# A change to a kernel

A Trainium2 kernel in raw Bass. Each change is traced through the code before it is run; then its result is given, and at the end why.

## The inputs

From the reference program:

~~~python
kernel_name = 'mk_decoder_preln_d2_seqx_r8_e20e03'
~~~

The reference program's inputs, by name, type and shape:

~~~text
x: float32 [64, 128, 128]
ctx_1024: float32 [64, 120, 128]
fside_BxS2_0: float32 [64, 120]
L0_attn_Wq: float32 [128, 128]
L0_attn_Wk: float32 [128, 128]
L0_attn_Wv: float32 [128, 128]
L0_attn_Wp: float32 [128, 128]
L0_attn_bp: float32 [128]
L0_xattn_Wq: float32 [128, 128]
L0_xattn_bq: float32 [128]
L0_xattn_Wk: float32 [128, 128]
L0_xattn_bk: float32 [128]
L0_xattn_Wv: float32 [128, 128]
L0_xattn_bv: float32 [128]
L0_xattn_Wo: float32 [128, 128]
L0_xattn_bo: float32 [128]
L0_ffn_Wm: float32 [128, 128]
L0_ffn_bm: float32 [128]
L0_ffn_expert_emb: float32 [16, 16]
L0_ffn_W1: float32 [16, 16, 64]
L0_ffn_b1: float32 [16, 64]
L0_ffn_W2: float32 [16, 64, 16]
L0_ffn_b2: float32 [16, 16]
L0_ffn_Wo: float32 [128, 128]
L0_ffn_bo: float32 [128]
L1_attn_wq: float32 [128, 128]
L1_attn_bq: float32 [128]
L1_attn_wk: float32 [128, 128]
L1_attn_bk: float32 [128]
L1_attn_wv: float32 [128, 128]
L1_attn_bv: float32 [128]
L1_attn_wo: float32 [128, 128]
L1_attn_bo: float32 [128]
L1_attn_rot_cos: float32 [512, 4]
L1_attn_rot_sin: float32 [512, 4]
L1_xattn_in_proj_weight: float32 [384, 128]
L1_xattn_in_proj_bias: float32 [384]
L1_xattn_out_proj_weight: float32 [128, 128]
L1_xattn_out_proj_bias: float32 [128]
L1_ffn_norm_scale: float32 [128]
L1_ffn_w_router: float32 [8, 128]
L1_ffn_w_up: float32 [8, 512, 128]
L1_ffn_w_down: float32 [8, 128, 256]
~~~

## The kernel

This version passes the check below. Parts that the changes do not touch are left out, as marked.

~~~python
import math
from contextlib import ExitStack
import concourse.bass as bass
from concourse import mybir
F32, F32R = mybir.dt.float32, mybir.dt.float32r
ACT = mybir.ActivationFunctionType
ALU = mybir.AluOpType
AX = mybir.AxisListType
BATCH, SEQ, EMB, CTX = 64, 128, 128, 120
HEADS, HD = 16, 8
G = 2
class Step:
# ... lines 13 to 24 left out
def need(eng, sem, value):
    if not isinstance(value, int) or value > 0:
        eng.wait_ge(sem, value)
class Semaphores:
# ... lines 29 to 31 left out
    def __call__(self, name):
        self.made.append(self.nc.alloc_semaphore(f"{self.tag}_{name}"))
# ... lines 34 to 41 left out
def attention_phase(nc, kind, tag, x_sb, const, stacks, dram):
    cross = kind in ("cross", "weighted")
    linear, scrambled, weighted = kind == "linear", kind == "scrambled", kind == "weighted"
# ... lines 45 to 59 left out
    ctx = ExitStack()
    with ctx:
        def sb(name, shape, dt=F32):
            return ctx.enter_context(nc.sbuf_tensor(f"{tag}_{name}", shape, dt))
        sem = Semaphores(nc, ctx, tag)
        def sem2(name):
            return [sem(f"{name}{r}") for r in range(2)]
        wq, wk, wv = sb("wq", [128, EMB]), sb("wk", [128, EMB]), sb("wv", [128, EMB])
# ... lines 68 to 80 left out
        if scrambled:
            vT, v_stack = sb("vT", [128, 2, qn]), sb("v_stack", [32, 4 * qn])
            k_placed, q_placed, v_placed = sb("k_placed", [128, 2, 4 * qn], F32R), sb("q_placed", [32, 2, 4 * qn], F32R), sb("v_placed", [32, 2, 4 * qn])
            rot, raw, raw_b = sb("rot", [128, 2, 4]), sb("raw", [128, 2, EMB]), sb("raw_b", [1, 2, EMB])
            rope_tmp, rot_b = sb("rope_tmp", [128, 2, 4, 16]), sb("rot_b", [1, 2, EMB])
            query_f, query_r, max_spread = sb("query_f", [128, 16], F32R), sb("query_r", [128, 8]), sb("max_spread", [128, 16 * G, 8], F32R)
# ... lines 87 to 93 left out
        weights_in, stats_done, mv_done = sem("weights_in"), sem("stats_done"), sem("mv_done")
# ... lines 95 to 109 left out
        if scrambled:
            max_spread_done, queries_made = sem("max_spread_done"), sem("queries_made")
# ... lines 112 to 114 left out
            rope_in, rope_mul, rope_add, rope_done = sem("rope_in"), sem("rope_mul"), sem("rope_add"), sem("rope_done")
# ... lines 116 to 141 left out
        n_weights = 8 if not linear else 5
        def pass_waits(eng):
            eng.sem_inc(passed[eng.engine], 1)
        with nc.Block() as block:
            @block.sync
            def _(sp):
# ... lines 148 to 152 left out
                if scrambled:
                    sp.dma_start(raw_b[:, 0, :], dram["bq"]).then_inc(weights_in, 16)
                    sp.dma_start(raw_b[:, 1, :], dram["bk"]).then_inc(weights_in, 16)
                    sp.dma_start(bv[:, 0:1], dram["bv"]).then_inc(weights_in, 16)
                    sp.dma_start(rot[:, 0, :], dram["cos"].broadcast_to([128, 4])).then_inc(rope_in, 16)
                    sp.dma_start(rot[:, 1, :], dram["sin"].broadcast_to([128, 4])).then_inc(rope_in, 16)
                    sp.wait_ge(rope_done, 1)
                    sp.dma_start(bq[:], rot_b[0:1, 0, :]).then_inc(rope_in, 16)
                    sp.dma_start(bk[:], rot_b[0:1, 1, :]).then_inc(rope_in, 16)
                elif not linear:
                    sp.dma_start(bq[:], dram["bq"]).then_inc(weights_in, 16)
                    sp.dma_start(bk[:], dram["bk"]).then_inc(weights_in, 16)
                    sp.dma_start(bv[:], dram["bv"].broadcast_to([128, EMB])).then_inc(weights_in, 16)
# ... lines 166 to 220 left out
            def _(pool):
                pool.wait_ge(weights_in, 16 * n_weights)
                def step(t):
# ... lines 224 to 227 left out
                    pool.tensor_tensor(x_sb[:, t.ds(G), :], x_sb[:, t.ds(G), :],
                                       bo[:].unsqueeze(1).broadcast_to([128, G, EMB]), ALU.add).then_inc(x_biased, 1)
# ... lines 230 to 254 left out
                    if not scrambled:
# ... lines 256 to 258 left out
                        if weighted:
                            a = const["abundance"][:keys, t.ds(G)].unsqueeze(2)
                            pool.tensor_tensor(v_sb[:keys, r], v_raw[:keys, r], a.broadcast_to([keys, G, EMB]), ALU.mult)
                            pool.tensor_tensor(den_w[:keys, r], const["ones"][:keys, 0:32].unsqueeze(1).broadcast_to([keys, G, 32]),
                                               a.broadcast_to([keys, G, 32]), ALU.mult).then_inc(v_ready, 1)
                        else:
                            pool.tensor_copy(v_sb[:keys, r], v_raw[:keys, r]).then_inc(v_ready, 1)
                run_steps(pool, step)
# ... lines 267 to 275 stand in the diff
                    act.wait_ge(logvar_done, s.count(1, 1))
                    need(act, xn_done, s.count(1, -1))
                    act.activation(rstd[:, s.ring, :], logvar[:, s.ring, :], ACT.Exp, scale=-0.5).then_inc(rstd_done, 1)
                def recip_of(s, b):
                    act.wait_ge(values_mm, s.count(8, 4 * b + 4))
                    need(act, recip_ready, s.count(2, b - 1))
                    act.activation(logden[:, b, :], den_ps[:], ACT.Ln, bias=const["eps_den" if linear else "zero"][:]).then_inc(logden_ready, 1)
# ... lines 283 to 285 left out
                def features(t):
                    for w, mm in enumerate((q_mm, k_mm)):
                        src = misc[(pos["q"] + w) % 2][:, 0:qn]
                        act.wait_ge(mm, t.count(1, 1))
                        need(act, feat_done, t.back(2).count(2, w + 1))
                        act.activation(feat[:, t.ring, w, 0, :], src, ACT.Exp)
                        act.activation(feat[:, t.ring, w, 1, :], src, ACT.Relu).then_inc(feat_act, 1)
                def high_parts(t):
                    r = t.ring
                    for w, (mm, hi, parts, bias, n) in enumerate(((q_mm, qhi_ready, q_parts, bq, qn), (k_mm, khi_ready, k_parts, bk, kn))):
                        src = misc[(pos["q"] + w) % 2][:, 0:n]
                        if linear:
                            act.wait_ge(feat_done, t.count(2, w + 1))
                            src = feat[:, r, w, 2, :]
# ... lines 300 to 305 left out
                        if scrambled:
# ... lines 307 to 309 left out
                        act.activation(parts[:, r, 0, :], src, ACT.Identity, bias=const["zero"][:] if linear else bias[:]).then_inc(hi, 1)
# ... lines 311 to 314 left out
                def group_q(t):
                    act.wait_ge(q_in[t.ring], t.half(16 * 4, 1))
# ... lines 317 to 322 stand in the diff
                    if live(t):
                        if cross:
# ... lines 325 to 330 left out
                        if scrambled:
# ... lines 332 to 336 left out
                    for slot in range(SLOTS):
# ... lines 338 to 354 left out
                        if slot == 9 and scrambled and live(t):
                            group_q(t)
# ... lines 357 to 385 stand in the diff
                    for b in range(G):
# ... lines 387 to 392 left out
                def normalise(s):
# ... lines 394 to 396 left out
                    for b in range(G):
                        last = dve.tensor_scalar(xn[:, s.ring, b, :], row_block(s, b), mv[:, s.ring, b, 0:1], rstd[:, s.ring, b:b + 1],
                                                 ALU.subtract, ALU.mult)
                    last.then_inc(xn_done, 1)
                def add_y(s, b):
                    dve.wait_ge(y_mm, s.count(2, b + 1))
                    dve.wait_ge(x_biased, s.count(1, 1))
                    dve.tensor_tensor(row_block(s, b), misc[pos[f"y{b}"] % 2][:, 0:EMB], row_block(s, b), ALU.add).then_inc(y_added, 1)
                def attend(s, b):
                    dve.wait_ge(recip_ready, s.count(2, b + 1))
                    need(dve, y_mm, s.count(2, b - 1))
                    def view(tile, order):
                        return tile.rearrange(f"p (j {order}) -> p j f r", j=4, f=16) if scrambled else tile
# ... lines 410 to 415 stand in the diff
                        need(dve, qlo_ready if w == 0 else klo_ready, t.count(1, -1))
                        dve.scalar_tensor_tensor(out=feat[:, t.ring, w, 2, :], in0=feat[:, t.ring, w, 0, :], scalar=1.0, in1=feat[:, t.ring, w, 1, :],
                                                 op0=ALU.min, op1=ALU.add).then_inc(feat_done, 1)
                def low_parts(t):
                    r = t.ring
                    for w, (hi, lo, parts, bias, n) in enumerate(((qhi_ready, qlo_ready, q_parts, bq, qn), (khi_ready, klo_ready, k_parts, bk, kn))):
                        dve.wait_ge(hi, t.count(1, 1))
                        if linear:
                            dve.tensor_tensor(parts[:, r, 1, :], feat[:, r, w, 2, :], parts[:, r, 0, :], ALU.subtract).then_inc(lo, 1)
                        else:
                            dve.scalar_tensor_tensor(out=parts[:, r, 1, :], in0=misc[(pos["q"] + w) % 2][:, 0:n], scalar=bias[:],
                                                     in1=parts[:, r, 0, :], op0=ALU.add, op1=ALU.subtract).then_inc(lo, 1)
                def take_values(t):
# ... lines 429 to 431 left out
                    if scrambled:
                        need(dve, v_in[r], t.half(16 * 4))
                        dve.tensor_scalar(vT[:, r, :], bank[:, 0:qn], bv[:, 0:1], None, ALU.add).then_inc(vT_ready, 1)
                    else:
                        src = bank[:keys, 0:G * EMB].rearrange("p (b e) -> p b e", b=G)
                        need(dve, v_ready, t.count(1, -1))
                        if linear:
                            dve.tensor_copy(v_raw[:keys, r], src).then_inc(vraw_ready, 1)
                        else:
                            dve.tensor_tensor(v_raw[:keys, r], src, bv[:keys].unsqueeze(1).broadcast_to([keys, G, EMB]), ALU.add).then_inc(vraw_ready, 1)
# ... lines 442 to 454 left out
                def maximum(B, n):
# ... lines 456 to 459 left out
                    dve.tensor_reduce(out=negmax[:, B.ring, :].rearrange("p (j q) -> p j q", j=4)[:, :, g * G + b],
                                      in_=score_ps[n % 2][:, 0:4 * keys].rearrange("p (j k) -> p j k", j=4),
                                      axis=AX.X, op=ALU.max, negate=True).then_inc(max_done, 1)
                def spread_maxima(B):
                    dve.wait_ge(max_done, B.count(8, 8))
                    dve.wait_ge(queries_made, 2)
                    need(dve, maxT_mm, B.count(1, 0))
                    dve.tensor_tensor(max_spread[:], negmax[:, B.ring, :].unsqueeze(2).broadcast_to([128, 16 * G, 8]),
                                      query_r[:].unsqueeze(1).broadcast_to([128, 16 * G, 8]), ALU.mult).then_inc(max_spread_done, 1)
                def mask(C, n):
                    dve.wait_ge(scoresT_mm, C.count(8, n + 1))
                    need(dve, values_mm, C.count(8, n - 7))
                    dve.tensor_tensor(probs[:, n, :].rearrange("p (j c) -> p j c", j=4), scoreT_ps[n % 2][:].rearrange("p (j c) -> p j c", j=4),
                                      const["causal"][:].unsqueeze(1).broadcast_to([128, 4, SEQ]), ALU.mult).then_inc(probs_ready, 1)
# ... lines 474 to 509 left out
            def _(pe):
                pe.wait_ge(weights_in, 16 * n_weights)
                if scrambled:
                    pe.wait_ge(rope_done, 1)
                rows = 96 if linear else 97
# ... lines 515 to 657 left out
class ExpertPhase:
    def __init__(self, nc, ctx, tag):
        self.nc, self.ctx, self.tag, self.steps_n = nc, ctx, tag, BATCH // GF
        self.sem = Semaphores(nc, ctx, tag)
    def sb(self, name, shape, dt=F32):
        return self.ctx.enter_context(self.nc.sbuf_tensor(f"{self.tag}_{name}", shape, dt))
# ... lines 664 to 674 left out
def experts_phase(nc, x_sb, const, ins):
    NH, NE, D, I = 8, 16, 16, 64
    with ExitStack() as ctx:
        ph = ExpertPhase(nc, ctx, "f0")
        sb, sem, live = ph.sb, ph.sem, ph.live
        wm, bm = sb("wm", [128, EMB]), sb("bm", [128, 1])
        emb = sb("emb", [128, NH * NE])
        w1_raw, w1_hi, w1 = sb("w1_raw", [96, NE * I]), sb("w1_hi", [96, NE * I], F32R), sb("w1", [96, NE * I], F32R)
        w2, b2 = sb("w2", [128, NE // 2, 32]), sb("b2", [128, 2])
        wo, bo = sb("wo", [128, EMB]), sb("bo", [128, EMB])
        spread = sb("spread", [128, 16, 128], F32R)
# ... lines 686 to 703 left out
        stack_free = sem("stack_free")
        stats_seen, loaded, zeroed, w1_split, prepared = sem("stats_seen"), sem("loaded"), sem("zeroed"), sem("w1_split"), sem("prepared")
        stats_done, mv_done, logvar_done, rstd_done, xn_done, x_biased = (sem(n) for n in (
            "stats_done", "mv_done", "logvar_done", "rstd_done", "xn_done", "x_biased"))
        xnT_mm, lnT_ready, h_mm, hT_ready, hhi_ready, hlo_ready = (sem(n) for n in (
            "xnT_mm", "lnT_ready", "h_mm", "hT_ready", "hhi_ready", "hlo_ready"))
        stacked = [sem(f"stacked{r}") for r in range(2)]
        logits_mm, shifted_ready, expd_ready, route_seq, first_ready, sum_ready = (sem(n) for n in (
            "logits_mm", "shifted_ready", "expd_ready", "route_seq", "first_ready", "sum_ready"))
        second_ready, pool_seq, chosen_ready, wT_mm, whi_ready, wT_ready = (sem(n) for n in (
            "second_ready", "pool_seq", "chosen_ready", "wT_mm", "whi_ready", "wT_ready"))
        hid_mm, act_ready, exp_mm, spread_mm, spread_ready, prod_ready, comb_mm, comb_ready, y_mm, y_added = (sem(n) for n in (
            "hid_mm", "act_ready", "exp_mm", "spread_mm", "spread_ready", "prod_ready", "comb_mm", "comb_ready", "y_mm", "y_added"))
        sums_done = sem("sums_done")
# ... lines 718 to 728 left out
        with nc.Block() as block:
            @block.sync
            def _(sp):
                for dst, name in ((wm, "wm"), (bm, "bm"), (emb, "emb"), (w2, "w2"), (b2, "b2"), (wo, "wo"), (gather, "gather")):
                    sp.dma_start(dst[:], ins[f"f0_{name}"]).then_inc(loaded, 16)
                sp.dma_start(bo[:], ins["f0_bo"].broadcast_to([128, EMB])).then_inc(loaded, 16)
                sp.dma_start(rank[:], ins["f0_rank"].broadcast_to([128, NE])).then_inc(loaded, 16)
                sp.wait_ge(zeroed, 3)
                for rep in range(3):
                    sp.dma_start(w1_raw[32 * rep:32 * rep + D, :], ins["f0_w1"]).then_inc(loaded, 16)
                for row in (D, 64 + D):
                    sp.dma_start(w1_raw[row:row + 1, :], ins["f0_b1"]).then_inc(loaded, 16)
                    for r in range(2):
                        sp.dma_start(raw_words(h_stack[r][row:row + 1, :, :]), const["ones"][0:NH * TOK // 128, :]).then_inc(loaded, 16)
                def step(t):
                    if live(t):
                        need(sp, hid_mm, t.back(1).count(64, 0))
                        sp.sem_inc(stack_free, 1)
                        sp.wait_ge(hlo_ready, t.count(1, 1))
                        for rep, part in enumerate((0, 1, 0)):
                            sp.dma_start(raw_words(h_stack[t.ring][32 * rep:32 * rep + D, :, :]), raw_words(h_parts[:, part, :])) \
                                .then_inc(stacked[t.ring], 16)
                ph.run_steps(sp, step)
            @block.gpsimd
            def _(pool):
                pool.memset(w1_raw[:], 0.0).then_inc(zeroed, 1)
                for r in range(2):
                    pool.memset(h_stack[r][:].bitcast(F32), 0.0).then_inc(zeroed, 1)
                pool.wait_ge(loaded, 16 * N_LOADS)
                pool.sem_inc(prepared, 1)
                def step(t):
                    if not live(t):
                        return
                    pool.wait_ge(hhi_ready, t.count(1, 1))
                    pool.wait_ge(hT_ready, t.count(1, 1))
                    need(pool, stacked[t.back(1).ring], (t.back(1).half(48, 1)) if not t.static or t.off > 0 else 0)
                    pool.tensor_tensor(h_parts[:, 1, :], hT[:], h_parts[:, 0, :], ALU.subtract).then_inc(hlo_ready, 1)
                    pool.wait_ge(route_seq, t.count(8, 7))
                    pool.tensor_tensor(grp(keyed[:]), grp(second[:]), rank[:].unsqueeze(1).broadcast_to([128, GF * NH, NE]), ALU.mult).then_inc(pool_seq, 1)
                    pool.wait_ge(second_ready, t.count(1, 1))
                    need(pool, wT_mm, t.count(1, 0))
                    pool.tensor_tensor(chosen[:], first[:], second[:], ALU.add).then_inc(pool_seq, 1)
                    pool.wait_ge(pool_seq, t.count(4, 2))
                    pool.wait_ge(expd_ready, t.count(1, 1))
                    pool.tensor_tensor(chosen[:], chosen[:], expd[:], ALU.mult).then_inc(pool_seq, 1)
                    pool.wait_ge(pool_seq, t.count(4, 3))
                    pool.wait_ge(sum_ready, t.count(1, 1))
                    pool.tensor_tensor(grp(chosen[:]), grp(chosen[:]), per_head(2), ALU.mult).then_inc(pool_seq, 1)
                    pool.wait_ge(xn_done, t.count(1, 1))
                    pool.tensor_tensor(x_sb[:, t.ds(GF), :], x_sb[:, t.ds(GF), :],
                                       bo[:].unsqueeze(1).broadcast_to([128, GF, EMB]), ALU.add).then_inc(x_biased, 1)
# ... lines 780 to 786 stand in the diff
                    act.wait_ge(logvar_done, s.count(1, 1))
# ... lines 788 to 793 stand in the diff
                        if live(t) and k == 2:
                            act.wait_ge(xnT_mm, t.count(1, 1))
                            act.activation(lnT[:], misc[:], ACT.Copy).then_inc(lnT_ready, 1)
                        if live(t) and k == 4:
                            act.wait_ge(h_mm, t.count(1, 1))
                            need(act, stacked[t.back(1).ring], (t.back(1).half(48, 1)) if not t.static or t.off > 0 else 0)
                            act.activation(h_parts[:, 0, :], misc[:], ACT.Identity, bias=bm[:]).then_inc(hhi_ready, 1)
                            act.activation(hT[:], misc[:], ACT.Identity, bias=bm[:]).then_inc(hT_ready, 1)
                        if k == 7 and (live(t) or live(t.back(-1))):
                            act.preload_act_table_set("natural_log_exp_and_others")
                            if live(t):
                                act.wait_ge(shifted_ready, t.count(1, 1))
                                act.activation(expd[:], shifted[:], ACT.Exp).then_inc(expd_ready, 1)
                            if live(t.back(-1)):
                                rstd_of(t.back(-1))
                            act.preload_act_table(ACT.Gelu)
                        if live(M):
                            for p in range(4):
                                n = 4 * k + p
                                act.wait_ge(hid_mm, M.count(64, n + 1))
                                if p == 0:
                                    need(act, exp_mm, M.count(64, n - 4))
                                act.activation(act_out_of(M, n), hid_bank(M, n)[:], ACT.Gelu).then_inc(act_ready, 1)
                        if live(t) and k == 15:
                            act.wait_ge(wT_mm, t.count(1, 1))
                            act.activation(wT[:, t.ring, 0, :], misc[:], ACT.Copy).then_inc(whi_ready, 1)
# ... lines 820 to 831 stand in the diff
                    for b in range(GF):
                        dve.bn_stats(stats[:, s.ring, b, :], row_block(s, b)).then_inc(stats_done, 1)
                    dve.wait_ge(stats_done, s.count(GF, GF))
                    dve.sem_inc(stats_seen, 1)
# ... lines 836 to 838 left out
                def normalise(s):
# ... lines 840 to 842 left out
                    for b in range(GF):
                        last = dve.tensor_scalar(xn[:, b, :], row_block(s, b), mv[:, s.ring, b, 0:1], rstd[:, s.ring, b:b + 1], ALU.subtract, ALU.mult)
# ... lines 845 to 850 stand in the diff
                    dve.wait_ge(route_seq, s.count(SEQ_N, n))
                def weigh(s, k):
# ... lines 853 to 855 left out
                    dve.scalar_tensor_tensor(out=prod[:, k % 2, :], in0=exp_ps[k % 2][:], scalar=b2[:, k % 2:k % 2 + 1], in1=spread_sb[:, k % 2, :],
                                             op0=ALU.add, op1=ALU.mult).then_inc(prod_ready, 1)
                def route(t, k):
                    ranks = rank[:].unsqueeze(1).broadcast_to([128, GF * NH, NE])
                    if k == 6:
                        dve.wait_ge(logits_mm, t.count(1, 1))
                        need(dve, pool_seq, t.count(4, 0))
                        link(dve.tensor_reduce(out=top[:, 0, :], in_=grp(misc[:]), axis=AX.X, op=ALU.max), t, 1)
                        dve.tensor_tensor(grp(shifted[:]), grp(misc[:]), per_head(0), ALU.subtract).then_inc(shifted_ready, 1)
                    if k == 7:
                        dve.wait_ge(shifted_ready, t.count(1, 1))
                        link(dve.scalar_tensor_tensor(out=grp(keyed[:]), in0=grp(shifted[:]), scalar=0.0, in1=ranks, op0=ALU.is_equal, op1=ALU.mult), t, 2)
# ... lines 868 to 880 left out
                    if k == 11:
                        dve.tensor_reduce(out=top[:, 1, :], in_=grp(expd[:]), axis=AX.X, op=ALU.add).then_inc(sums_done, 1)
                        dve.wait_ge(sums_done, t.count(1, 1))
                        dve.reciprocal(top[:, 2, :], top[:, 1, :]).then_inc(sum_ready, 1)
                def step(t):
                    M, O = t.back(1), t.back(2)
                    for k in range(16):
# ... lines 888 to 902 left out
                        if k == 8 and live(O):
# ... lines 904 to 906 left out
                            dve.tensor_tensor(xs, misc[:], xs, ALU.add).then_inc(y_added, 1)
                        if k == 13 and live(t.back(-1)):
                            normalise(t.back(-1))
                        if k == 15 and live(t):
                            dve.wait_ge(whi_ready, t.count(1, 1))
                            dve.tensor_tensor(wT[:, t.ring, 1, :], misc[:], wT[:, t.ring, 0, :], ALU.subtract).then_inc(wT_ready, 1)
                ph.run_steps(dve, step)
            @block.tensor
            def _(pe):
                pe.wait_ge(prepared, 2)
# ... lines 917 to 991 left out
def mixture_phase(nc, x_sb, const, ins):
    NE, HID = 8, 256
    with ExitStack() as ctx:
        ph = ExpertPhase(nc, ctx, "f1")
        sb, sem, live = ph.sb, ph.sem, ph.live
        w_raw, w_hi, w_lo = sb("w_raw", [128, NE * 2 * HID]), sb("w_hi", [128, NE * 2 * HID], F32R), sb("w_lo", [128, NE * 2 * HID], F32R)
        wd, wr, norm_scale = sb("wd", [128, NE, 2, EMB]), sb("wr", [128, NE]), sb("norm_scale", [128, 1])
        rank = sb("rank", [128, NE])
        eps_both = sb("eps_both", [128, 1])
# ... lines 1001 to 1007 left out
        top = sb("top", [128, 7, GF])
        silu, h = sb("silu", [128, 2, TOK]), sb("h", [128, 4, TOK])
        banks = [ctx.enter_context(nc.psum_tensor(f"f1_bank{n}", [128, 512], F32)) for n in range(7)]
        gate_ps, u_ps, y_ps, misc = banks[0:2], banks[2:4], banks[4:6], banks[6]
        stats_seen, loaded, prepared, w_split, rest_seq = sem("stats_seen"), sem("loaded"), sem("prepared"), sem("w_split"), sem("rest_seq")
        stats_done, mv_done, logvar_done, rstd_done, xn_done, xr_done, skip_added = (sem(n) for n in (
            "stats_done", "mv_done", "logvar_done", "rstd_done", "xn_done", "xr_done", "skip_added"))
        xr_transposed, xT_ready, xhi_ready, xlo_ready, logits_mm, route_seq, second_exp, weights_ready = (sem(n) for n in (
            "xr_transposed", "xT_ready", "xhi_ready", "xlo_ready", "logits_mm", "route_seq", "second_exp", "weights_ready"))
        gate_mm, u_mm, silu_ready, h_ready, down_mm, y_added = (sem(n) for n in (
# ... lines 1018 to 1020 left out
        def per_token(n):
            return top[:, n, :].unsqueeze(2).broadcast_to([128, GF, NE])
        with nc.Block() as block:
            @block.sync
            def _(sp):
                for dst, name in ((w_raw, "w_up"), (wd, "wd"), (wr, "wr"), (norm_scale, "norm_scale")):
                    sp.dma_start(dst[:], ins[f"f1_{name}"]).then_inc(loaded, 16)
                sp.dma_start(rank[:], ins["f1_rank"].broadcast_to([128, NE])).then_inc(loaded, 16)
            @block.gpsimd
            def _(pool):
                pool.memset(eps_both[:], 1e-5 * 1e-6).then_inc(prepared, 1)
                pool.wait_ge(loaded, 16 * 5)
                pool.sem_inc(prepared, 1)
                def step(t):
                    if live(t):
                        pool.wait_ge(xn_done, t.count(1, 1))
                        pool.wait_ge(xr_done, t.count(1, 1))
                        pool.tensor_tensor(x_sb[:, t.ds(GF), :], x_sb[:, t.ds(GF), :], xn[:], ALU.add).then_inc(skip_added, 1)
# ... lines 1039 to 1045 stand in the diff
                    act.activation(logvar[:, s.ring, 1, :], mv[:, s.ring, :, 1], ACT.Ln, bias=eps_both[:], scale=1.0 + 1e-6).then_inc(logvar_done, 1)
                    act.wait_ge(logvar_done, s.count(1, 1))
# ... lines 1048 to 1053 stand in the diff
                        if k == 1 and live(t):
                            act.wait_ge(xr_transposed, t.count(1, 1))
                            need(act, logits_mm, t.count(1, 0))
                            act.activation(x_hi[:, t.ring, :], misc[:], ACT.Identity, scale=norm_scale[:]).then_inc(xhi_ready, 1)
                            act.activation(xT[:], misc[:], ACT.Identity, scale=norm_scale[:]).then_inc(xT_ready, 1)
                        if k == 5 and (live(t) or live(t.back(-1))):
                            act.preload_act_table_set("natural_log_exp_and_others")
                            if live(t):
                                act.wait_ge(route_seq, t.count(8, 6))
                                act.activation(top[:, 4, :], top[:, 2, :], ACT.Exp).then_inc(second_exp, 1)
                            if live(t.back(-1)):
                                rstd_of(t.back(-1))
                            act.preload_act_table(ACT.Silu)
                        if live(M):
                            for n in (2 * k, 2 * k + 1):
                                act.wait_ge(gate_mm, M.count(16, n + 1))
                                need(act, h_ready, M.count(16, n - 1))
                                act.activation(silu[:, n % 2, :], gate_ps[n % 2][:], ACT.Silu).then_inc(silu_ready, 1)
# ... lines 1072 to 1081 stand in the diff
                    for b in range(GF):
                        dve.bn_stats(stats[:, s.ring, b, :], row_block(s, b)).then_inc(stats_done, 1)
                    dve.wait_ge(stats_done, s.count(GF, GF))
                    dve.sem_inc(stats_seen, 1)
# ... lines 1086 to 1088 left out
                def normalise(s):
# ... lines 1090 to 1093 left out
                    for dst, which, done in ((xr, 1, xr_done), (xn, 0, xn_done)):
                        for b in range(GF):
                            last = dve.tensor_scalar(dst[:, b, :], row_block(s, b), mv[:, s.ring, b, 0:1], rstd[:, s.ring, which, b:b + 1],
                                                     ALU.subtract, ALU.mult)
# ... lines 1098 to 1109 left out
                def choose_second(t):
                    dve.scalar_tensor_tensor(out=shifted[:], in0=first[:], scalar=-3.0e38, in1=shifted[:], op0=ALU.mult, op1=ALU.add).then_inc(rest_seq, 1)
                    dve.wait_ge(rest_seq, t.count(3, 1))
                    link(dve.tensor_reduce(out=top[:, 2, :], in_=grp(shifted[:]), axis=AX.X, op=ALU.max), t, 6)
                    dve.tensor_tensor(grp(second[:]), grp(shifted[:]), per_token(2), ALU.is_equal).then_inc(rest_seq, 1)
                    dve.wait_ge(rest_seq, t.count(3, 2))
                    dve.tensor_tensor(grp(keyed[:]), grp(second[:]), rank[:].unsqueeze(1).broadcast_to([128, GF, NE]), ALU.mult).then_inc(rest_seq, 1)
                    dve.wait_ge(rest_seq, t.count(3, 3))
                    link(dve.tensor_reduce(out=top[:, 3, :], in_=grp(keyed[:]), axis=AX.X, op=ALU.max), t, 7)
                    link(dve.tensor_tensor(grp(second[:]), grp(keyed[:]), per_token(3), ALU.is_equal), t, 8)
                def weigh_chosen(t):
                    dve.wait_ge(second_exp, t.count(1, 1))
                    dve.tensor_scalar(top[:, 5, :], top[:, 4, :], 1.0, None, ALU.add)
                    dve.tensor_tensor(grp(chosen[:]), grp(second[:]), per_token(4), ALU.mult).then_inc(weights_ready, 1)
                    dve.wait_ge(weights_ready, t.count(3, 1))
                    dve.reciprocal(top[:, 6, :], top[:, 5, :])
                    dve.tensor_tensor(chosen[:], chosen[:], first[:], ALU.add).then_inc(weights_ready, 1)
                    dve.wait_ge(weights_ready, t.count(3, 2))
# ... lines 1128 to 1133 stand in the diff
                        dve.wait_ge(weights_ready, s.count(3, 3))
                        dve.wait_ge(skip_added, s.count(1, 1))
                    else:
                        dve.wait_ge(y_added, s.count(NE, e))
                    for b in range(GF):
                        last = dve.scalar_tensor_tensor(out=row_block(s, b), in0=y_ps[e % 2][:, b * EMB:(b + 1) * EMB],
                                                        scalar=weights[:, s.ring, b * NE + e:b * NE + e + 1], in1=row_block(s, b),
                                                        op0=ALU.mult, op1=ALU.add)
                    last.then_inc(y_added, 1)
                def step(t):
                    M = t.back(1)
                    for k in range(NE):
                        for n in (2 * k, 2 * k + 1):
                            if live(M):
# ... lines 1148 to 1150 left out
                                dve.tensor_tensor(h[:, n % 4, :], u_ps[n % 2][:], silu[:, n % 2, :], ALU.mult).then_inc(h_ready, 1)
                        if k == 1 and live(t):
                            dve.wait_ge(xT_ready, t.count(1, 1))
                            dve.wait_ge(xhi_ready, t.count(1, 1))
                            dve.tensor_tensor(x_lo[:, t.ring, :], xT[:], x_hi[:, t.ring, :], ALU.subtract).then_inc(xlo_ready, 1)
# ... lines 1156 to 1166 left out
                        if live(s):
                            mix(s, e)
                ph.run_steps(dve, step)
            @block.tensor
            def _(pe):
                pe.wait_ge(prepared, 3)
                def up(ps, s, col):
                    x_h, x_l = x_hi[:, s.ring, :], x_lo[:, s.ring, :]
                    pe.matmul(ps[:], w_hi[:, col:col + 128], x_h, start=True, stop=False)
                    pe.matmul(ps[:], w_hi[:, col:col + 128], x_l, start=False, stop=False)
                    return pe.matmul(ps[:], w_lo[:, col:col + 128], x_h, start=False, stop=True)
# ... lines 1178 to 1240 left out
def setup_constants(nc, ctx, ins):
    def sb(name, shape, dt=F32):
        return ctx.enter_context(nc.sbuf_tensor(name, shape, dt))
    x_sb = sb("x_sb", [128, BATCH, EMB])
    const = {name: sb(f"const_{name}", shape) for name, shape in (
        ("ident", [128, 128]), ("ones", [128, 128]), ("causal", [128, 128]), ("eps_ln", [128, 1]), ("eps_den", [128, 1]),
        ("eps_rms", [128, 1]), ("zero", [128, 1]), ("abundance", [128, BATCH]))}
    made, loaded = ctx.enter_context(nc.semaphore("made")), ctx.enter_context(nc.semaphore("loaded"))
    with nc.Block() as block:
        @block.sync
        def _(sp):
            for part in range(4):
# ... lines 1253 to 1259 stand in the diff
            pool.memset(const["ones"][:], 1.0).then_inc(made, 1)
            pool.wait_ge(made, 2)
            pool.affine_select(out=const["ident"][:], in_=const["ident"][:], compare_op=ALU.not_equal, fill=1.0, base=0,
                               pattern=[[-1, 128]], channel_multiplier=1)
            pool.affine_select(out=const["causal"][:], in_=const["ones"][:], compare_op=ALU.is_ge, fill=0.0, base=0,
                               pattern=[[1, 128]], channel_multiplier=-1)
        @block.vector
# ... lines 1267 to 1274 stand in the diff
        "q_blocks": [sb(f"q_blocks{r}", [128, 4, 4 * G * SEQ]) for r in range(2)],
        "k_blocks": [sb(f"k_blocks{r}", [128, 4, 4 * G * SEQ]) for r in range(2)],
        "k_stack": [sb(f"k_stack{r}", [128, 4 * G * SEQ]) for r in range(2)],
        "q_hi": [sb(f"q_hi{r}", [128, 4 * G * SEQ]) for r in range(2)],
# ... lines 1279 to 1284 stand in the diff
                pool.memset(stacks["k_stack"][r][:].bitcast(F32), 0.0).then_inc(zeroed, 1)
                pool.memset(stacks["q_hi"][r][:].bitcast(F32), 0.0).then_inc(zeroed, 1)
                pool.memset(stacks["k_blocks"][r][:].bitcast(F32), 0.0).then_inc(zeroed, 1)
            pool.wait_ge(zeroed, 6)
            for r in range(2):
                pool.memset(stacks["k_stack"][r][96:97, :].bitcast(F32), 1.0)
        @block.vector
        def _(dve):
            for r in range(2):
                dve.memset(stacks["q_blocks"][r][:].bitcast(F32), 0.0)
# ... lines 1295 to 1305 stand in the diff
        attention_pair("stacks0", (("linear", "a0"), ("cross", "c0")))
        if "f0" in phases:
            experts_phase(nc, x_sb, const, ins)
        attention_pair("stacks1", (("scrambled", "a1"), ("weighted", "c1")))
        if "f1" in phases:
            mixture_phase(nc, x_sb, const, ins)
        stored = ctx.enter_context(nc.semaphore("stored"))
        with nc.Block() as block:
            @block.sync
            def _(sp):
                for part in range(4):
                    n = BATCH // 4
                    sp.dma_start(out[part * n:(part + 1) * n].rearrange("b s e -> s b e"), x_sb[:, part * n:(part + 1) * n, :]).then_inc(stored, 16)
                sp.wait_ge(stored, 64)
# ... lines 1320 to 1337 left out
    for tag, (wq, wk, wv, wo, bq, bk, bv, bo) in {
        "c0": [a[f"L0_xattn_{n}"] for n in ("Wq", "Wk", "Wv", "Wo", "bq", "bk", "bv", "bo")],
        "c1": [w[:128], w[128:256], w[256:], wo, b[:128], b[128:256], b[256:], bo],
    }.items():
# ... lines 1342 to 1362 left out
~~~

## The check

Each version is built for the chip and then run in the instruction-level simulator with its race detector on. The run must end, and the outputs must be finite and agree with the reference within bounds. A version can fail by a data race, a semaphore race, a deadlock, NaN or inf, wrong values, a read of memory that it has not written, or a refusal by the build. The simulator fills memory that was never written with NaN and refuses most reads of bytes that still belong to an earlier tile.

## Change 1, to the kernel above

~~~diff
--- before.py
+++ after.py
@@ -267,9 +267,6 @@
             @block.scalar
             def _(act):
                 act.preload_act_table_set("natural_log_exp_and_others")
-                act.wait_ge(weights_in, 16 * n_weights)
-                if scrambled:
-                    act.wait_ge(rope_in, 64)
                 def rstd_of(s):
                     act.wait_ge(mv_done, s.count(1, 1))
                     act.activation(logvar[:, s.ring, :], mv[:, s.ring, :, 1], ACT.Ln, bias=const["eps_ln"][:]).then_inc(logvar_done, 1)
@@ -317,6 +314,9 @@
                     need(act, scores_mm, t.back(1).count(8, 0))
                     act.activation(grouped(q_hi[t.ring][0:32, :]), placed(q_placed[:, t.ring, :]), ACT.Copy).then_inc(q_grouped, 1)
                 rstd_of(Step(0, 0))
+                act.wait_ge(weights_in, 16 * n_weights)
+                if scrambled:
+                    act.wait_ge(rope_in, 64)
                 def step(t):
                     C = t.back(2)
                     r = t.ring
@@ -357,29 +357,6 @@
                 run_steps(act, step)
             @block.vector
             def _(dve):
-                dve.wait_ge(weights_in, 16 * n_weights)
-                if scrambled:
-                    ident = const["ident"][:]
-                    dve.tensor_reduce(out=query_f[:], in_=ident.rearrange("p (f r) -> p f r", r=8), axis=AX.X, op=ALU.max).then_inc(queries_made, 1)
-                    dve.tensor_reduce(out=query_r[:], in_=ident.rearrange("p (f r) -> p r f", r=8), axis=AX.X, op=ALU.max).then_inc(queries_made, 1)
-                    dve.wait_ge(rope_in, 32)
-                    turns = 0
-                    for src, rows in ((raw, 128), (raw_b, 1)):
-                        for w in range(2):
-                            out = (wq, wk)[w][:] if rows == 128 else rot_b[:, w, :]
-                            pair = src[:, w, :].rearrange("p (i e f) -> p e i f", e=2, f=16)
-                            turned = out.rearrange("p (i e f) -> p e i f", e=2, f=16)
-                            cos, sin = (rot[0:rows, n, :].unsqueeze(2).broadcast_to([rows, 4, 16]) for n in range(2))
-                            for e, (p, q, op) in enumerate(((cos, sin, ALU.subtract), (sin, cos, ALU.add))):
-                                need(dve, rope_add, turns)
-                                dve.tensor_tensor(rope_tmp[0:rows, 0], pair[:, 0], p, ALU.mult).then_inc(rope_mul, 1)
-                                dve.tensor_tensor(rope_tmp[0:rows, 1], pair[:, 1], q, ALU.mult).then_inc(rope_mul, 1)
-                                turns += 1
-                                dve.wait_ge(rope_mul, 2 * turns)
-                                dve.tensor_tensor(turned[:, e], rope_tmp[0:rows, 0], rope_tmp[0:rows, 1], op).then_inc(rope_add, 1)
-                    dve.wait_ge(rope_add, turns)
-                    dve.sem_inc(rope_done, 1)
-                    dve.wait_ge(rope_in, 64)
                 def row_block(s, b):
                     return x_sb[:, s.ds1(G, b), :].rearrange("p a e -> p (a e)")
                 def stats_of(s):
@@ -410,6 +387,29 @@
                     dve.tensor_tensor(view(attended[:, b, :], "r f"), view(out_ps[:], "f r"), view(recip[:, b, :], "f r"), ALU.mult).then_inc(attended_ready, 1)
                 stats_of(Step(0, 0))
                 normalise(Step(0, 0))
+                dve.wait_ge(weights_in, 16 * n_weights)
+                if scrambled:
+                    ident = const["ident"][:]
+                    dve.tensor_reduce(out=query_f[:], in_=ident.rearrange("p (f r) -> p f r", r=8), axis=AX.X, op=ALU.max).then_inc(queries_made, 1)
+                    dve.tensor_reduce(out=query_r[:], in_=ident.rearrange("p (f r) -> p r f", r=8), axis=AX.X, op=ALU.max).then_inc(queries_made, 1)
+                    dve.wait_ge(rope_in, 32)
+                    turns = 0
+                    for src, rows in ((raw, 128), (raw_b, 1)):
+                        for w in range(2):
+                            out = (wq, wk)[w][:] if rows == 128 else rot_b[:, w, :]
+                            pair = src[:, w, :].rearrange("p (i e f) -> p e i f", e=2, f=16)
+                            turned = out.rearrange("p (i e f) -> p e i f", e=2, f=16)
+                            cos, sin = (rot[0:rows, n, :].unsqueeze(2).broadcast_to([rows, 4, 16]) for n in range(2))
+                            for e, (p, q, op) in enumerate(((cos, sin, ALU.subtract), (sin, cos, ALU.add))):
+                                need(dve, rope_add, turns)
+                                dve.tensor_tensor(rope_tmp[0:rows, 0], pair[:, 0], p, ALU.mult).then_inc(rope_mul, 1)
+                                dve.tensor_tensor(rope_tmp[0:rows, 1], pair[:, 1], q, ALU.mult).then_inc(rope_mul, 1)
+                                turns += 1
+                                dve.wait_ge(rope_mul, 2 * turns)
+                                dve.tensor_tensor(turned[:, e], rope_tmp[0:rows, 0], rope_tmp[0:rows, 1], op).then_inc(rope_add, 1)
+                    dve.wait_ge(rope_add, turns)
+                    dve.sem_inc(rope_done, 1)
+                    dve.wait_ge(rope_in, 64)
                 def finish_features(t):
                     for w in range(2):
                         dve.wait_ge(feat_act, t.count(2, w + 1))
@@ -780,7 +780,6 @@
                 ph.run_steps(pool, step)
             @block.scalar
             def _(act):
-                act.wait_ge(prepared, 1)
                 def rstd_of(s):
                     act.wait_ge(mv_done, s.count(1, 1))
                     act.activation(logvar[:, s.ring, :], mv[:, s.ring, :, 1], ACT.Ln, bias=const["eps_ln"][:]).then_inc(logvar_done, 1)
@@ -788,6 +787,7 @@
                     act.activation(rstd[:, s.ring, :], logvar[:, s.ring, :], ACT.Exp, scale=-0.5).then_inc(rstd_done, 1)
                 act.preload_act_table_set("natural_log_exp_and_others")
                 rstd_of(Step(0, 0))
+                act.wait_ge(prepared, 1)
                 def step(t):
                     M = t.back(1)
                     for k in range(16):
@@ -820,12 +820,6 @@
                 ph.run_steps(act, step)
             @block.vector
             def _(dve):
-                dve.wait_ge(prepared, 1)
-                dve.tensor_copy(spread[:].rearrange("p a (e o) -> p (a e) o", o=16), const["ident"][:].unsqueeze(2).broadcast_to([128, 128, 16]))
-                dve.tensor_copy(w1_hi[:], w1_raw[:]).then_inc(w1_split, 1)
-                dve.wait_ge(w1_split, 1)
-                dve.tensor_copy(w1[0:64, :], w1_hi[0:64, :])
-                dve.tensor_tensor(w1[64:96, :], w1_raw[64:96, :], w1_hi[64:96, :], ALU.subtract).then_inc(prepared, 1)
                 def row_block(s, b):
                     return x_sb[:, s.ds1(GF, b), :].rearrange("p a e -> p (a e)")
                 def stats_of(s):
@@ -845,6 +839,12 @@
                     last.then_inc(xn_done, 1)
                 stats_of(Step(0, 0))
                 normalise(Step(0, 0))
+                dve.wait_ge(prepared, 1)
+                dve.tensor_copy(spread[:].rearrange("p a (e o) -> p (a e) o", o=16), const["ident"][:].unsqueeze(2).broadcast_to([128, 128, 16]))
+                dve.tensor_copy(w1_hi[:], w1_raw[:]).then_inc(w1_split, 1)
+                dve.wait_ge(w1_split, 1)
+                dve.tensor_copy(w1[0:64, :], w1_hi[0:64, :])
+                dve.tensor_tensor(w1[64:96, :], w1_raw[64:96, :], w1_hi[64:96, :], ALU.subtract).then_inc(prepared, 1)
                 SEQ_N = 8
                 def link(ins_, s, n):
                     ins_.then_inc(route_seq, 1)
@@ -1039,7 +1039,7 @@
                 ph.run_steps(pool, step)
             @block.scalar
             def _(act):
-                act.wait_ge(prepared, 2)
+                act.wait_ge(prepared, 1)
                 def rstd_of(s):
                     act.wait_ge(mv_done, s.count(1, 1))
                     act.activation(logvar[:, s.ring, 0, :], mv[:, s.ring, :, 1], ACT.Ln, bias=const["eps_ln"][:])
@@ -1048,6 +1048,7 @@
                     act.activation(rstd[:, s.ring, :, :], logvar[:, s.ring, :, :], ACT.Exp, scale=-0.5).then_inc(rstd_done, 1)
                 act.preload_act_table_set("natural_log_exp_and_others")
                 rstd_of(Step(0, 0))
+                act.wait_ge(prepared, 2)
                 def step(t):
                     M = t.back(1)
                     for k in range(NE):
@@ -1072,10 +1073,6 @@
                 ph.run_steps(act, step)
             @block.vector
             def _(dve):
-                dve.wait_ge(prepared, 2)
-                dve.tensor_copy(w_hi[:], w_raw[:]).then_inc(w_split, 1)
-                dve.wait_ge(w_split, 1)
-                dve.tensor_tensor(w_lo[:], w_raw[:], w_hi[:], ALU.subtract).then_inc(prepared, 1)
                 def row_block(s, b):
                     return x_sb[:, s.ds1(GF, b), :].rearrange("p a e -> p (a e)")
                 def stats_of(s):
@@ -1128,6 +1125,10 @@
                     dve.tensor_tensor(grp(weights[:, t.ring, :]), grp(chosen[:]), per_token(6), ALU.mult).then_inc(weights_ready, 1)
                 stats_of(Step(0, 0))
                 normalise(Step(0, 0))
+                dve.wait_ge(prepared, 2)
+                dve.tensor_copy(w_hi[:], w_raw[:]).then_inc(w_split, 1)
+                dve.wait_ge(w_split, 1)
+                dve.tensor_tensor(w_lo[:], w_raw[:], w_hi[:], ALU.subtract).then_inc(prepared, 1)
                 def mix(s, e):
                     dve.wait_ge(down_mm, s.count(NE, e + 1))
                     if e == 0:
@@ -1253,7 +1254,6 @@
                 n = BATCH // 4
                 sp.dma_start(x_sb[:, part * n:(part + 1) * n, :], ins["x"][part * n:(part + 1) * n].rearrange("b s e -> s b e")).then_inc(loaded, 16)
             sp.dma_start(const["abundance"][:CTX, :], ins["abundance"]).then_inc(loaded, 16)
-            sp.wait_ge(loaded, 16 * 5)
         @block.gpsimd
         def _(pool):
             pool.memset(const["ident"][:], 0.0).then_inc(made, 1)
@@ -1267,8 +1267,8 @@
         def _(dve):
             for name, value in (("eps_ln", 1e-5), ("eps_den", 1e-6), ("eps_rms", 1e-6), ("zero", 0.0)):
                 dve.memset(const[name][:], value)
-    return x_sb, const
-def setup_stacks(nc, ctx, tag):
+    return x_sb, const, loaded
+def setup_stacks(nc, ctx, tag, loaded):
     def sb(name, shape):
         return ctx.enter_context(nc.sbuf_tensor(f"{tag}_{name}", shape, F32R))
     stacks = {
@@ -1279,6 +1279,9 @@
     }
     zeroed = Semaphores(nc, ctx, tag)("zeroed")
     with nc.Block() as block:
+        @block.sync
+        def _(sp):
+            sp.wait_ge(loaded, 16 * 5)
         @block.gpsimd
         def _(pool):
             for r in range(2):
@@ -1295,11 +1298,11 @@
     return stacks
 def decoder(nc, ins, out, phases=ALL_PHASES):
     with ExitStack() as ctx:
-        x_sb, const = setup_constants(nc, ctx, ins)
+        x_sb, const, loaded = setup_constants(nc, ctx, ins)
         def attention_pair(tag, pair):
             with ExitStack() as pair_ctx:
                 pair = [(kind, p) for kind, p in pair if p in phases]
-                stacks = setup_stacks(nc, pair_ctx, tag) if pair else None
+                stacks = setup_stacks(nc, pair_ctx, tag, loaded) if pair or tag == "stacks0" else None
                 for kind, p in pair:
                     names = [k for k in ("wq", "wk", "wv", "wo", "bo", "bq", "bk", "bv", "cos", "sin") if f"{p}_{k}" in ins]
                     attention_phase(nc, kind, p, x_sb, const, stacks, {**{k: ins[f"{p}_{k}"] for k in names}, "ctx": ins["ctx"]})
~~~

### Trace

1. The hunks, in order.
- Attention ACT: the `weights_in` and `rope_in` waits move below `rstd_of(Step(0, 0))`.
- Attention DVE: the `weights_in` wait, query reductions and rotation of `raw`/`raw_b` into `wq`, `wk`, `rot_b` move below `normalise(Step(0, 0))`.
- Experts ACT: `wait_ge(prepared, 1)` moves below the first `rstd_of`.
- Experts DVE: the building of `spread`, `w1_hi`, `w1` moves below the first `normalise`.
- Mixture ACT: the early wait drops from `prepared` 2 to 1; a wait for 2 follows `rstd_of`.
- Mixture DVE: the split into `w_hi`, `w_lo` moves below `normalise`.
- Setup: SP's wait for `loaded` 80 moves from `setup_constants` into `setup_stacks`, with the semaphore passed along.

2. Attention ACT. Does `rstd_of` need a weight? It reads `mv`, `const["eps_ln"]` and `logvar`, and writes `rstd`. `mv` is covered by `act.wait_ge(mv_done, ...)`. The constant was memset in an earlier Block. The biases `bq` and `bk` are first read inside `step`, after the moved waits. Closed.

3. Attention DVE, scrambled. Can the move form a cycle? DVE does stats, waits for ACT's `rstd_done`, and ACT now reaches that activation without `rope_in` 64. DVE then waits 32, which the cos and sin DMAs supply. Eight turns give `rope_mul` 16 and `rope_add` 8; `rope_done` becomes 1. SP sends `bq` and `bk`, taking `rope_in` to 64. ACT and DVE both pass. With ACT's old early wait for 64 this order would have been circular, but that wait has moved as well.

4. The PE side: `pe.wait_ge(rope_done, 1)` still precedes its reads of `wq` and `wk`. `queries_made` is raised before `spread_maxima` waits for 2. The opening lines of `normalise` are left out; the printed part writes only `xn`. No cycle appears.

5. Experts. `prepared` gets 1 from Pool after `loaded`, then 1 from DVE's `w1` write. DVE issues that write only after `dve.wait_ge(prepared, 1)`, so the first value is always Pool's. `pe.wait_ge(prepared, 2)` still guards `w1`. `rstd_of` needs neither `bm` nor another load. Pool changes `x_sb` only after `xn_done`, which follows DVE's reads. Closed.

6. Setup. Who guards the first read of `x_sb`? The DMAs can outlive the first Block, but its other engines touch only constants. SP waits for 80 in the stacks0 Block, and that call is made when `tag == "stacks0"` even with an empty pair. The stack memsets use separate tensors. `loaded` lives in the outer `ctx`; in stacks1 the wait is already met. The first stats come after that Block. Closed.

7. Mixture DVE. `w_raw` is read after `prepared` 2, which includes Pool's `sem_inc` after five loads. `w_lo` supplies the third increment, and `pe.wait_ge(prepared, 3)` guards `w_hi` and `w_lo`. That increment cannot contribute early, since DVE waits for 2 first.

8. Mixture ACT at 1. The Pool lines are `pool.memset(eps_both[:], ...).then_inc(prepared, 1)`, `pool.wait_ge(loaded, 16 * 5)` and `pool.sem_inc(prepared, 1)`. Which increment makes the value 1? The memset's fires on completion. The five DMAs come from SP and do not depend on the memset. No Pool wait on `prepared` stands between memset and `sem_inc`. In its PSUM page the Trainium skill says a sequencer instruction waits only for earlier engine instructions to be dispatched, and that such an increment is no completion signal.

9. Hence, if `loaded` reaches 80 while the memset is unfinished, `sem_inc` may make 1 first. ACT would then pass `wait_ge(prepared, 1)` and read `bias=eps_both[:]` in the second `logvar` activation. Do `stats_done` or `mv_done` order the memset? They come from DVE and say nothing about Pool. With the old value 2 both increments were needed, so order did not matter; 1 can be met by either.

10. How likely is the bad order in time? The memset covers one element per partition and the loads are large, so the memset normally finishes first. Values would then be right; the exposure is to an ordering check. Whether the detector treats Pool's later `sem_inc` as following the memset's completion is not settled by the printed code.

11. Weighing. The relocations close without a cycle or missing write. The one open place is the mixture wait for 1, which two increments with no completion order can satisfy. The forecast is a semaphore race there, with the possible unordered read of `eps_both` its consequence. A pass remains plausible if same-engine increments count as ordered.

Verdict before the run: it fails with a semaphore race (chance of passing: 45 in 100).

### Result

The version failed with a semaphore race.

~~~text
SemaphoreRace: Pool (I-14755) increments semaphore 104:f1_prepared from 1 to 2 and is not ordered after Activation (I-14808)'s wait for it >= 1, which can be met by Pool (I-14753) (incremented it to 1) and also by this update: on hardware the wait may pass after either.
~~~

## Trying a fix

Steps 8 and 9 found it: `I-14753` is Pool's `eps_both` memset increment, `I-14755` Pool's `sem_inc`, and `I-14808` ACT's lowered wait for 1. A repair must order `sem_inc` after the counted increment, so Pool has to wait for 1 before it.

~~~diff
--- before.py
+++ after.py
@@ -1030,4 +1030,5 @@
             def _(pool):
                 pool.memset(eps_both[:], 1e-5 * 1e-6).then_inc(prepared, 1)
+                pool.wait_ge(prepared, 1)
                 pool.wait_ge(loaded, 16 * 5)
                 pool.sem_inc(prepared, 1)
~~~

Pool's new wait can be met only by the memset, so `sem_inc` follows the increment that ACT's wait counts. DVE's third increment already follows its wait for 2. Counts and totals stay the same, and the memset depends on nothing, so no cycle forms. The remaining risk is a later fault hidden by this one, such as an ordering in left-out lines of the mixture phase; the trace's other steps make that unlikely. Chance of passing: 90 in 100.

The patched version passed the check.

The run confirms that Pool's `wait_ge(prepared, 1)` clears the semaphore race and that no second fault lay behind it in the simulator; the patched version was not run on a chip. The patch cures the fault and keeps ACT's lowered wait. Pool has nothing else to issue there before its loads arrive. "A repair must order `sem_inc`" is too strong: a separate semaphore for the memset would do too.

## Why change 1 failed

An increment that a wait for at least a count did not count is safe if it is ordered after the wait, or after the increments that the wait counted. The message shows the first missing; Pool's queue alone did not supply the second. Before the change, ACT's wait for 2 needed both Pool increments, whichever landed first.

A chip could be harmed in principle: an early `sem_inc` would let ACT read `eps_both` before the memset lands. That needs five DMAs to finish before a memset of one element per partition, which is improbable; not run.

The trace in hindsight. The forecast was right, and for the right cause; steps 8 and 9 decided it. Step 10 left open whether the detector treats Pool's `sem_inc` as ordered after the memset's completion; the message settles that it does not. Step 3 leaned on opening lines of `normalise` that are left out, as step 4 admits; the patched version keeps those moves and passes. The message reports only the semaphore race; the unordered read of `eps_both` in step 9 is its possible consequence, and Pool's new wait closes that too.

To carry over. When a wait asks for less than a semaphore's full count, list every increment that could help to meet it, and require that each one that the wait does not count be ordered after the wait or after the increments that it counts, as Pool's `sem_inc` is in the patched version; an engine-attached increment followed by a bare `sem_inc` on the same queue does not give that order.
